# A change to a kernel

A Trainium2 kernel in raw Bass. Each change is traced through the code before it is run; then its result is given, and at the end why.

## The inputs

From the reference program:

~~~python
kernel_name = 'mk_flamingo_gated_d1_seqx_r2_4f3292'
~~~

The reference program's inputs, by name, type and shape:

~~~text
x: float32 [4, 1024, 1024]
ctx_2048: float32 [4, 1024, 1024]
g_xattn: float32 [1]
g_ffn: float32 [1]
L0_xattn_w: float32 [1024]
L0_xattn_u: float32 [1024]
L0_ffn_W0: float32 [4096, 1024]
L0_ffn_bias0: float32 [4096]
L0_ffn_W1: float32 [1024, 4096]
L0_ffn_bias1: float32 [1024]
~~~

## The kernel

This version passes the check below.

~~~python
from contextlib import ExitStack
import numpy as np
import concourse.bass as bass
from concourse import mybir
ALU = mybir.AluOpType
ACT = mybir.ActivationFunctionType
F32 = mybir.dt.float32
F16 = mybir.dt.float16
P = 128
B, L, H, N = 4, 1024, 1024, 4096
CB = H // P
TILES = L // P
HALF = 512
HT = HALF // P
UNITS = 2 * CB
NB = N // P
Q = 4
STEPS = NB // Q
assert STEPS == CB == 8 and TILES == 8
GROUPS1 = 2 * NB
GROUPS = GROUPS1 + 2 * CB
BANKS = 4
EPS = 1e-5
NEG_INF = -1e38
R_CAP = 60.0
W_SCALE = 1024.0
def groups_through(b, step):
    if step < STEPS:
        return GROUPS * b + 2 * Q * (step + 1)
    return GROUPS * b + GROUPS1 + 2 * (step - STEPS + 1)
def groups_through_0(v):
    if v < 2 * STEPS:
        return Q * (v + 1)
    return GROUPS1 + 2 * (v - 2 * STEPS + 1)
def build(nc, x, vT, g_xattn, g_ffn, w, u, w0, bias0, w1, bias1, out):
    x2_dram = nc.dram_tensor("x2_dram", (B, CB, P, TILES, P), F32).ap()
    parts_dram = nc.dram_tensor("parts_dram", (2 * STEPS, P, 2 * Q * 1024), F16).ap()
    x2_view = x2_dram.rearrange("b c p t h -> b t p c h")
    with ExitStack() as ctx:
        def sb(name, shape, dt=F32):
            return ctx.enter_context(nc.sbuf_tensor(name, shape, dt))
        def ps(name, shape, dt=F32):
            return ctx.enter_context(nc.psum_tensor(name, shape, dt))
        def sem(name):
            return ctx.enter_context(nc.semaphore(name))
        def sems(name, n=2):
            return [sem(f"{name}{i}") for i in range(n)]
        ident = sb("ident", [P, P])
        ident16 = sb("ident16", [P, P], F16)
        gates = sb("gates", [P, 2])
        tg = sb("tg", [P, 2])
        power = sb("power", [P, 1])
        w_u = sb("w_u", [P, 2, UNITS])
        b0 = sb("b0", [P, NB])
        b1 = sb("b1", [P, CB])
        xin = sb("xin", [P, 2, H])
        xres = sb("xres", [P, 2, H])
        xh = sb("xh", [P, H], F16)
        stats = sb("stats", [P, 2, 2, 6])
        mv = sb("mv", [P, 2, 2])
        rstd = sb("rstd", [P, 2, 2])
        K = sb("K", [P, UNITS, HALF])
        uV = sb("uV", [P, 2, HALF])
        uOE = sb("uOE", [P, 2, 2, HALF + 1])
        uA = sb("uA", [P, 2, HALF])
        uR = sb("uR", [P, 2, HALF])
        st_o = sb("st_o", [P, UNITS + CB])
        st_pq = sb("st_pq", [P, UNITS + CB, 2])
        XT = sb("XT", [P, CB, L], F16)
        DT = sb("DT", [P, NB, L], F16)
        stage = sb("stage", [P, 3, 1024])
        W = sb("W", [P, 2, 2, Q, 1024], F16)
        e16 = sb("e16", [P, 2, HALF], F16)
        xo = sb("xo", [P, 2, TILES, P])
        rings = [[stage[:, i, :] for i in range(3)] + [xo[:, i, :, :].rearrange("p t h -> p (t h)") for i in range(2)],
                 [stage[:, i, :] for i in range(3)]]
        def ring_slot(g):
            before = [k % 5 if k < NB else k % 3 for k in range(g)]
            slot = g % 5 if g < NB else g % 3
            return slot, before.count(slot)
        acc = [ps(f"acc{i}", [P, HALF]) for i in range(BANKS)]
        trA = ps("trA", [P, CB, P])
        trX = ps("trX", [P, CB, P], F16)
        trE = ps("trE", [P, HT, P], F16)
        s_const = sem("const_landed")
        s_tg = sem("tg_ready")
        s_pool0 = sem("pool_constants")
        s_dve0 = sem("dve_constants")
        x_landed, xr_landed, v_landed = sems("x_landed"), sems("xr_landed"), sems("v_landed")
        x2_stored, xo_landed, out_stored = sems("x2_stored"), sems("xo_landed"), sems("out_stored")
        wst_landed, w_landed, w_stored = sems("wst_landed", 5), sems("w_landed"), sems("w_stored")
        bn_done, mv_done, ve_done, rstd_done = (sems(n) for n in ("bn_done", "mv_done", "ve_done", "rstd_done"))
        xn_ready, kt_done, k_copied = sem("xn_ready"), sem("kt_done"), sem("k_copied")
        yt_done, x2_done, xh_ready = sem("yt_done"), sem("x2_done"), sem("xh_ready")
        xt_done, xt_copied = sem("xt_done"), sem("xt_copied")
        o_seeded, o_scanned, o_saved = sem("o_seeded"), sem("o_scanned"), sem("o_saved")
        d1_done, d2_done, z_raw, z_done = sem("d1_done"), sem("d2_done"), sem("z_raw"), sem("z_done")
        e2_done, a2_done, r_done = sem("e2_done"), sem("a2_done"), sem("r_done")
        ev_done, rv_done = sem("ev_done"), sem("rv_done")
        pq_seeded, q_scanned, p_scanned, pq_saved = (sem(n) for n in ("pq_seeded", "q_scanned", "p_scanned", "pq_saved"))
        den_done, num_done, rec_done, y_done = sem("den_done"), sem("num_done"), sem("rec_done"), sem("y_done")
        hi_done, ws_done, lo_done = sem("hi_done"), sem("ws_done"), sem("lo_done")
        mm_done, acc_drained = sem("mm_done"), sem("acc_drained")
        et_done, out_added = sem("et_done"), sem("out_added")
        block = ctx.enter_context(nc.Block())
        @block.sync
        def _(sp):
            def load_x(T, slot):
                if not (isinstance(T, int) and T < 2):
                    sp.wait_ge(kt_done, T - 1)
                sp.dma_start(xin[:, slot, :], x[T]).then_inc(x_landed[slot], 16)
            def load_xr(b, tile):
                slot, T = tile % 2, TILES * b + tile
                if not (isinstance(T, int) and T < 2):
                    sp.wait_ge(x2_stored[slot], 64 * b + 16 * (tile // 2))
                    sp.wait_ge(xh_ready, T - 1)
                sp.dma_start(xres[:, slot, :], x[T]).then_inc(xr_landed[slot], 16)
            def store_x2(b, tile):
                sp.wait_ge(x2_done, TILES * b + tile + 1)
                sp.dma_start(x2_view[b, tile], xres[:, tile % 2, :].rearrange("p (c h) -> p c h", c=CB))\
                    .then_inc(x2_stored[tile % 2], 16)
            def load_v(b, pair):
                for j in range(2):
                    if not (isinstance(b, int) and isinstance(pair, int) and b == 0 and pair == 0):
                        sp.wait_ge(y_done, UNITS * b + 2 * pair + j - 1)
                    sp.dma_start(uV[:, j, :], vT[b, 2 * pair + j]).then_inc(v_landed[j], 16)
            def load_piece(g):
                slot, n = ring_slot(g)
                if n:
                    last = g - 5 if g < NB else g - 3
                    sp.wait_ge(lo_done, NB if last < NB <= g else last + 1)
                src = w0[g] if g < NB else w1[g - NB]
                sp.dma_start(rings[g // NB][slot], src).then_inc(wst_landed[slot], 16)
            def store_piece(g):
                s = g // Q
                sp.wait_ge(lo_done, g + 1)
                sp.dma_start(parts_dram[s].rearrange("p (a q n) -> p a q n", a=2, q=Q)[:, :, g % Q, :],
                             W[:, s % 2, :, g % Q, :]).then_inc(w_stored[s % 2], 16)
            def turn_piece(g):
                ahead = 5 if g < NB else 3
                if g + ahead < (NB if g < NB else 2 * NB):
                    load_piece(g + ahead)
                store_piece(g)
            def load_parts(s, slot, groups):
                sp.wait_ge(mm_done, groups)
                sp.dma_start(W[:, slot, :, :, :].rearrange("p a q n -> p (a q n)"), parts_dram[s])\
                    .then_inc(w_landed[slot], 16)
            load_x(0, 0)
            load_x(1, 1)
            sp.dma_start(w_u[:, 0, 0:CB], w).then_inc(s_const, 16)
            sp.dma_start(w_u[:, 0, CB:UNITS], w).then_inc(s_const, 16)
            sp.dma_start(w_u[:, 1, 0:CB], u).then_inc(s_const, 16)
            sp.dma_start(w_u[:, 1, CB:UNITS], u).then_inc(s_const, 16)
            sp.dma_start(gates[:, 0:1], g_xattn).then_inc(s_const, 16)
            sp.dma_start(gates[:, 1:2], g_ffn).then_inc(s_const, 16)
            sp.dma_start(b0[:, :], bias0).then_inc(s_const, 16)
            sp.dma_start(b1[:, :], bias1).then_inc(s_const, 16)
            load_v(0, 0)
            load_x(2, 0)
            load_x(3, 1)
            load_xr(0, 0)
            load_xr(0, 1)
            for g in range(5):
                load_piece(g)
            for item in ("v1", 0, 1, "v2", 2, 3, 4, "v3", 5, 6, 7):
                if isinstance(item, int):
                    turn_piece(item)
                else:
                    load_v(0, int(item[1]))
            load_x(4, 0)
            load_x(5, 1)
            for T in range(HT):
                store_x2(0, T)
                if T + 2 < HT:
                    load_xr(0, T + 2)
            load_v(0, 4)
            load_x(6, 0)
            load_x(7, 1)
            load_xr(0, 4)
            load_xr(0, 5)
            for g in range(2 * Q, NB):
                if g in V_P1:
                    load_v(0, V_P1[g])
                turn_piece(g)
            load_x(8, 0)
            load_x(9, 1)
            for slot in range(2):
                sp.wait_ge(w_stored[slot], 16 * NB // 2)
            load_parts(0, 0, groups_through_0(STEPS - 2))
            for T in range(HT, TILES):
                store_x2(0, T)
                if T + 2 < TILES:
                    load_xr(0, T + 2)
            load_parts(1, 1, groups_through_0(STEPS - 1))
            for T in range(TILES + 2, 2 * TILES):
                load_x(T, T % 2)
            load_v(1, 0)
            load_xr(1, 0)
            load_xr(1, 1)
            for s in range(2, STEPS):
                load_parts(s, s % 2, groups_through_0(STEPS + s - 2))
                if s in (2, 4, 5, 7):
                    load_v(1, {2: 1, 4: 2, 5: 3, 7: 4}[s])
            for g in range(NB, NB + 3):
                load_piece(g)
            for g in range(NB, NB + Q):
                turn_piece(g)
            def store_out(b, s):
                sp.wait_ge(out_added, 2 * CB * b + 2 * (s + 1))
                sp.dma_start(out[b, s], xo[:, s % 2, :, :]).then_inc(out_stored[s % 2], 16)
            def second_product(b, pairs, split=False, front=True, more=True):
                for s in range(STEPS):
                    if s in pairs:
                        load_v(b + 1, pairs[s])
                    if not split and s + 1 < STEPS:
                        load_parts(STEPS + s + 1, (s + 1) % 2, groups_through(b, STEPS + s - 1))
                    if s + 1 == STEPS and more:
                        if split:
                            for slot in range(2):
                                sp.wait_ge(w_stored[slot], 16 * NB)
                        load_parts(0, 0, groups_through(b, 2 * STEPS - 2))
                    if not (isinstance(b, int) and b == 0 and s < 2):
                        sp.wait_ge(out_stored[s % 2], 64 * b + 16 * (s // 2))
                    if s == 0:
                        for i in range(2):
                            sp.wait_ge(x2_stored[i], 64 * (b + 1))
                    sp.dma_start(xo[:, s % 2, :, :], x2_dram[b, s]).then_inc(xo_landed[s % 2], 16)
                    if front:
                        store_x2(b + 1, s)
                        if s + 2 < TILES:
                            load_xr(b + 1, s + 2)
                    if split and s + 1 < STEPS:
                        for g in range(NB + Q * (s + 1), NB + Q * (s + 2)):
                            turn_piece(g)
                    if s >= 1:
                        store_out(b, s - 1)
            second_product(0, {0: 5, 1: 6, 2: 7}, split=True)
            def first_product(b, front=True):
                nb = b + 1
                def step(s, j):
                    load_parts(s + 1, (j + 1) % 2, GROUPS * b + 2 * Q * s)
                for s in range(HT):
                    if front:
                        load_x(TILES * nb + 2 * s, 0)
                        load_x(TILES * nb + 2 * s + 1, 1)
                    step(s, s % 2)
                    if front and s >= 1:
                        load_v(nb, s - 1)
                    if s == 0:
                        store_out(b - 1, STEPS - 1)
                if front:
                    load_xr(nb, 0)
                    load_xr(nb, 1)
                with sp.Fori(HT // 2, STEPS // 2) as p:
                    for j in range(2):
                        step(2 * p + j, j)
                        if front:
                            load_v(nb, 2 * p + j - 1)
            with sp.Fori(1, B - 1) as b:
                first_product(b)
                second_product(b, {0: 7})
            first_product(B - 1, front=False)
            second_product(B - 1, {}, front=False, more=False)
            store_out(B - 1, STEPS - 1)
            for slot in range(2):
                sp.wait_ge(out_stored[slot], 64 * B)
        @block.gpsimd
        def _(pool):
            nc.gpsimd.memset(ident[:, :], 0.0).then_inc(s_pool0, 1)
            nc.gpsimd.memset(power[:, :], -0.5).then_inc(s_pool0, 1)
            nc.gpsimd.memset(st_o[:, :], NEG_INF).then_inc(s_pool0, 1)
            nc.gpsimd.memset(st_pq[:, :, :], 0.0).then_inc(s_pool0, 1)
            pool.wait_ge(s_pool0, 4)
            nc.gpsimd.affine_select(out=ident[:, :], in_=ident[:, :], compare_op=ALU.not_equal, fill=1.0,
                                    base=0, pattern=[[-1, P]], channel_multiplier=1).then_inc(s_pool0, 1)
            pool.wait_ge(s_pool0, 5)
            nc.gpsimd.tensor_copy(ident16[:, :], ident[:, :]).then_inc(s_pool0, 1)
            def rstd_of(i, T):
                pool.wait_ge(ve_done[i], T + 1)
                nc.gpsimd.tensor_tensor(rstd[:, i, 1:2], rstd[:, i, 0:1], power[:, :], ALU.pow)\
                    .then_inc(rstd_done[i], 1)
            def products(b, pair):
                for j in range(2):
                    n = UNITS * b + 2 * pair + j
                    pool.wait_ge(e2_done, n + 1)
                    pool.wait_ge(v_landed[j], 16 * (CB * b + pair + 1))
                    pool.wait_ge(d2_done, n + 1)
                    pool.wait_ge(z_raw, n + 1)
                    pool.wait_ge(o_saved, n + 1)
                    nc.gpsimd.tensor_tensor(uOE[:, j, 0, 1:], uOE[:, j, 1, 1:], uV[:, j, :], ALU.mult)\
                        .then_inc(ev_done, 1)
                for j in range(2):
                    n = UNITS * b + 2 * pair + j
                    pool.wait_ge(r_done, n + 1)
                    pool.wait_ge(ev_done, n + 1)
                    nc.gpsimd.tensor_tensor(uV[:, j, :], uR[:, j, :], uV[:, j, :], ALU.mult)\
                        .then_inc(rv_done, 1)
            def lo_piece(g):
                pool.wait_ge(ws_done, g + 1)
                nc.gpsimd.tensor_tensor(W[:, (g // Q) % 2, 1, g % Q, :], rings[g // NB][ring_slot(g)[0]],
                                        W[:, (g // Q) % 2, 0, g % Q, :], ALU.subtract).then_inc(lo_done, 1)
            for T in range(HT):
                rstd_of(0, T)
            products(0, 0)
            for g in (0, 1):
                lo_piece(g)
            products(0, 1)
            for g in (2, 3, 4):
                lo_piece(g)
            products(0, 2)
            for g in (5, 6):
                lo_piece(g)
            products(0, 3)
            lo_piece(7)
            for T in range(HT):
                rstd_of(1, T)
            for T in range(HT, TILES):
                rstd_of(0, T)
            for s in range(STEPS):
                for q in range(Q):
                    if 1 <= s < STEPS - 1:
                        lo_piece(Q * (s + 1) + q)
                    if (s, q) in FRONT_P1:
                        products(0, FRONT_P1[s, q])
            for T in range(HT, TILES):
                rstd_of(1, T)
            for T in range(TILES, 2 * TILES):
                rstd_of(0, T)
            for pair in range(5):
                products(1, pair)
            for q in range(Q):
                lo_piece(NB + q)
            for s in range(STEPS):
                rstd_of(1, TILES + s)
                if s in FRONT_M0:
                    products(1, FRONT_M0[s])
                if s + 1 < STEPS:
                    for q in range(Q):
                        lo_piece(NB + Q * (s + 1) + q)
            with pool.Fori(1, B - 1) as b:
                for s in range(HT):
                    rstd_of(0, TILES * (b + 1) + 2 * s)
                    rstd_of(0, TILES * (b + 1) + 2 * s + 1)
                    if s >= 1:
                        products(b + 1, s - 1)
                with pool.Fori(HT - 1, CB - 1) as pair:
                    products(b + 1, pair)
                rstd_of(1, TILES * (b + 1))
                products(b + 1, CB - 1)
                with pool.Fori(1, TILES) as t:
                    rstd_of(1, TILES * (b + 1) + t)
        @block.scalar
        def _(act):
            act.wait_ge(s_const, 16 * 8)
            nc.scalar.activation(tg[:, :], gates[:, :], ACT.Tanh).then_inc(s_tg, 1)
            def copy_k(b, tile, first=False):
                act.wait_ge(kt_done, TILES * b + tile + 1)
                if not first:
                    act.wait_ge(yt_done, TILES * (b - 1) + (TILES if isinstance(tile, int) and tile >= HT else HT))
                h = tile // HT
                nc.scalar.activation(K[:, CB * h:CB * (h + 1), P * (tile % HT):P * (tile % HT + 1)],
                                     trA[:, :, :], ACT.Copy).then_inc(k_copied, 1)
            def copy_xt(b, tile):
                act.wait_ge(xt_done, TILES * b + tile + 1)
                nc.scalar.activation(XT[:, :, P * tile:P * (tile + 1)], trX[:, :, :], ACT.Copy)\
                    .then_inc(xt_copied, 1)
            def exps(b, pair):
                n = UNITS * b + 2 * pair
                for j in range(2):
                    act.wait_ge(d1_done, n + j + 1)
                    nc.scalar.activation(uOE[:, j, 1, 1:], uOE[:, j, 1, 1:], ACT.Exp).then_inc(e2_done, 1)
                for j in range(2):
                    act.wait_ge(d2_done, n + j + 1)
                    nc.scalar.activation(uA[:, j, :], uA[:, j, :], ACT.Exp).then_inc(a2_done, 1)
                for j in range(2):
                    act.wait_ge(z_done, n + j + 1)
                    nc.scalar.activation(uR[:, j, :], uR[:, j, :], ACT.Exp).then_inc(r_done, 1)
            def hi_piece(g):
                s = g // Q
                v = s if s < STEPS else s + STEPS
                slot, n = ring_slot(g)
                piece = rings[g // NB][slot]
                act.wait_ge(wst_landed[slot], 16 * (n + 1))
                if g % Q == 0 and v >= 2:
                    act.wait_ge(mm_done, groups_through_0(v - 2))
                    act.wait_ge(w_stored[s % 2], 16 * Q * (s // 2))
                nc.scalar.activation(W[:, s % 2, 0, g % Q, :], piece, ACT.Copy, scale=W_SCALE)\
                    .then_inc(hi_done, 1)
                act.wait_ge(hi_done, g + 1)
                nc.scalar.activation(piece, piece, ACT.Copy, scale=W_SCALE)\
                    .then_inc(ws_done, 1)
            def gelu(m, nb, half, bank):
                act.wait_ge(mm_done, m + 1)
                nc.scalar.activation(DT[:, nb, HALF * half:HALF * (half + 1)], acc[bank][:, :], ACT.Gelu,
                                     bias=b0[:, bass.ds(nb, 1)], scale=1.0 / W_SCALE).then_inc(acc_drained, 1)
            def round_e(b, s, half):
                act.wait_ge(mm_done, GROUPS * b + GROUPS1 + 2 * s + half + 1)
                if not (isinstance(b, int) and b == 0 and s == 0):
                    act.wait_ge(et_done, 2 * CB * b + 2 * s + half - 1)
                nc.scalar.activation(e16[:, half, :], acc[(2 * s + half) % BANKS][:, :], ACT.Identity,
                                     bias=b1[:, s:s + 1], scale=1.0 / W_SCALE).then_inc(acc_drained, 1)
            for T in range(HT):
                copy_k(0, T, first=True)
            exps(0, 0)
            for g in (0, 1):
                hi_piece(g)
            exps(0, 1)
            for g in (2, 3, 4):
                hi_piece(g)
            exps(0, 2)
            for g in (5, 6):
                hi_piece(g)
            exps(0, 3)
            hi_piece(7)
            for T in range(HT):
                copy_xt(0, T)
            for s in range(STEPS):
                for q in range(Q):
                    if s == 0:
                        copy_k(0, HT + q, first=True)
                    gelu(Q * s + q, Q * s + q, 0, q)
                    if 1 <= s < STEPS - 1:
                        hi_piece(Q * (s + 1) + q)
                    if (s, q) in FRONT_P1:
                        exps(0, FRONT_P1[s, q])
            for T in range(HT, TILES):
                copy_xt(0, T)
            for s in range(STEPS):
                for q in range(Q):
                    gelu(NB + Q * s + q, Q * s + q, 1, q)
                    if s < 2:
                        copy_k(1, Q * s + q)
                    if (s, q) in FRONT_P2:
                        exps(1, FRONT_P2[s, q])
                    if s == STEPS - 1:
                        hi_piece(NB + q)
            def second_product(b, pairs, split=False, front=True):
                for s in range(STEPS):
                    if s in pairs:
                        exps(b + 1, pairs[s])
                    if split and s + 1 < STEPS:
                        hi_piece(NB + Q * (s + 1))
                        hi_piece(NB + Q * (s + 1) + 1)
                    round_e(b, s, 0)
                    if front:
                        copy_xt(b + 1, s)
                    if split and s + 1 < STEPS:
                        hi_piece(NB + Q * (s + 1) + 2)
                        hi_piece(NB + Q * (s + 1) + 3)
                    round_e(b, s, 1)
            second_product(0, FRONT_M0, split=True)
            def first_product(b, front=True):
                def step(s, tiles, pair):
                    for q in range(Q):
                        for half in range(2):
                            i = 2 * q + half
                            gelu(GROUPS * b + 2 * Q * s + i, Q * s + q, half, i % BANKS)
                            if i in (1, 2) and tiles is not None:
                                copy_k(b + 1, tiles + i - 1)
                            if i == 3 and pair is not None:
                                exps(b + 1, pair)
                for s in range(HT):
                    step(s, 2 * s if front else None, s - 1 if front and s else None)
                with act.Fori(HT, STEPS) as s:
                    step(s, None, s - 1 if front else None)
            with act.Fori(1, B - 1) as b:
                first_product(b)
                second_product(b, {0: CB - 1})
            first_product(B - 1, front=False)
            second_product(B - 1, {}, front=False)
        @block.vector
        def _(dve):
            def norm_stats(i, b, tile, src, normalised):
                T = TILES * b + tile
                first = isinstance(T, int) and T == 0
                if not first:
                    dve.wait_ge(normalised, T)
                    dve.wait_ge(mv_done[i], T)
                both = 2 * T + 2 if isinstance(T, int) else dve.to_reg(2 * T + 2)
                for h in range(2):
                    nc.vector.bn_stats(stats[:, i, h, :], src[:, 512 * h:512 * (h + 1)]).then_inc(bn_done[i], 1)
                dve.wait_ge(s_pool0, 6)
                dve.wait_ge(bn_done[i], both)
                nc.vector.bn_aggr(mv[:, i, :], stats[:, i, :, :].rearrange("p h k -> p (h k)"))\
                    .then_inc(mv_done[i], 1)
                dve.wait_ge(mv_done[i], T + 1)
                nc.vector.tensor_scalar(rstd[:, i, 0:1], mv[:, i, 1:2], EPS, None, ALU.add).then_inc(ve_done[i], 1)
            def normalise(i, b, tile, out, src, sem):
                dve.wait_ge(rstd_done[i], TILES * b + tile + 1)
                nc.vector.tensor_scalar(out, src, mv[:, i, 0:1], rstd[:, i, 1:2], ALU.subtract, ALU.mult)\
                    .then_inc(sem, 1)
            def norm_k(b, tile):
                slot = tile % 2
                dve.wait_ge(x_landed[slot], 16 * (HT * b + tile // 2 + 1))
                norm_stats(0, b, tile, xin[:, slot, :], xn_ready)
                normalise(0, b, tile, xin[:, slot, :], xin[:, slot, :], xn_ready)
            def residual(b, tile):
                slot = tile % 2
                dve.wait_ge(yt_done, TILES * b + tile + 1)
                dve.wait_ge(xr_landed[slot], 16 * (HT * b + tile // 2 + 1))
                nc.vector.scalar_tensor_tensor(
                    xres[:, slot, :], trA[:, :, :].rearrange("p c h -> p (c h)"), tg[:, 0:1],
                    xres[:, slot, :], ALU.mult, ALU.add).then_inc(x2_done, 1)
                dve.wait_ge(x2_done, TILES * b + tile + 1)
                norm_stats(1, b, tile, xres[:, slot, :], xh_ready)
            def norm_x2(b, tile):
                if not (isinstance(b, int) and b == 0 and tile == 0):
                    dve.wait_ge(xt_done, TILES * b + tile)
                normalise(1, b, tile, xh[:, :], xres[:, tile % 2, :], xh_ready)
            def units(b, pair):
                n = UNITS * b + 2 * pair
                first = isinstance(n, int) and n == 0
                u = [2 * pair + j for j in range(2)]
                k = [K[:, u[j], :] for j in range(2)]
                before = [[uOE[:, j, i, 0:HALF] for i in range(2)] for j in range(2)]
                now = [[uOE[:, j, i, 1:] for i in range(2)] for j in range(2)]
                for j in range(2):
                    if not first:
                        dve.wait_ge(y_done, n + j - 1)
                        dve.wait_ge(o_saved, n + j - 1)
                    nc.vector.tensor_copy(uOE[:, j, 0, 0:1], st_o[:, bass.ds(u[j], 1)]).then_inc(o_seeded, 1)
                for j in range(2):
                    nc.vector.tensor_tensor_scan(now[j][0], w_u[:, 0, bass.ds(u[j], 1)].to_broadcast([P, HALF]),
                                                 k[j], st_o[:, bass.ds(u[j], 1)], ALU.add, ALU.max)\
                        .then_inc(o_scanned, 1)
                for j in range(2):
                    dve.wait_ge(o_scanned, n + j + 1)
                    nc.vector.tensor_tensor(now[j][1], k[j], now[j][0], ALU.subtract).then_inc(d1_done, 1)
                for j in range(2):
                    dve.wait_ge(o_seeded, n + j + 1)
                    nc.vector.scalar_tensor_tensor(uA[:, j, :], before[j][0], w_u[:, 0, bass.ds(u[j], 1)],
                                                   now[j][0], ALU.add, ALU.subtract).then_inc(d2_done, 1)
                for j in range(2):
                    nc.vector.scalar_tensor_tensor(uR[:, j, :], k[j], w_u[:, 1, bass.ds(u[j], 1)],
                                                   before[j][0], ALU.add, ALU.subtract).then_inc(z_raw, 1)
                for j in range(2):
                    nc.vector.tensor_copy(st_o[:, bass.ds(u[j] + CB, 1)], uOE[:, j, 0, HALF:]).then_inc(o_saved, 1)
                for j in range(2):
                    dve.wait_ge(z_raw, n + j + 1)
                    nc.vector.tensor_scalar(uR[:, j, :], uR[:, j, :], R_CAP, None, ALU.min).then_inc(z_done, 1)
                for j in range(2):
                    dve.wait_ge(d2_done, n + j + 1)
                    if not first:
                        dve.wait_ge(pq_saved, n + j - 1)
                    nc.vector.tensor_copy(uOE[:, j, :, 0], st_pq[:, u[j], :]).then_inc(pq_seeded, 1)
                for j in range(2):
                    dve.wait_ge(a2_done, n + j + 1)
                    dve.wait_ge(ev_done, n + j + 1)
                    nc.vector.tensor_tensor_scan(now[j][1], uA[:, j, :], now[j][1],
                                                 st_pq[:, u[j], 1:2], ALU.mult, ALU.add).then_inc(q_scanned, 1)
                for j in range(2):
                    nc.vector.tensor_tensor_scan(now[j][0], uA[:, j, :], now[j][0],
                                                 st_pq[:, u[j], 0:1], ALU.mult, ALU.add).then_inc(p_scanned, 1)
                for j in range(2):
                    dve.wait_ge(rv_done, n + j + 1)
                    dve.wait_ge(pq_seeded, n + j + 1)
                    dve.wait_ge(q_scanned, n + j + 1)
                    nc.vector.tensor_tensor(uR[:, j, :], uR[:, j, :], before[j][1], ALU.add).then_inc(den_done, 1)
                for j in range(2):
                    dve.wait_ge(p_scanned, n + j + 1)
                    nc.vector.tensor_tensor(uV[:, j, :], uV[:, j, :], before[j][0], ALU.add).then_inc(num_done, 1)
                for j in range(2):
                    nc.vector.tensor_copy(st_pq[:, u[j] + CB, :], uOE[:, j, :, HALF]).then_inc(pq_saved, 1)
                for j in range(2):
                    dve.wait_ge(den_done, n + j + 1)
                    nc.vector.reciprocal(uR[:, j, :], uR[:, j, :]).then_inc(rec_done, 1)
                for j in range(2):
                    dve.wait_ge(rec_done, n + j + 1)
                    dve.wait_ge(num_done, n + j + 1)
                    nc.vector.tensor_tensor(k[j], uV[:, j, :], uR[:, j, :], ALU.mult).then_inc(y_done, 1)
            def add_out(b, s, half):
                dve.wait_ge(et_done, 2 * CB * b + 2 * s + half + 1)
                dve.wait_ge(xo_landed[s % 2], 16 * (CB // 2 * b + s // 2 + 1))
                o = xo[:, s % 2, HT * half:HT * (half + 1), :].rearrange("p t h -> p (t h)")
                nc.vector.scalar_tensor_tensor(o, trE[:, :, :].rearrange("p t h -> p (t h)"), tg[:, 1:2], o,
                                               ALU.mult, ALU.add).then_inc(out_added, 1)
            def posts(b, tiles):
                for t in tiles:
                    residual(b, t)
                    norm_x2(b, t)
            for t in range(HT):
                norm_k(0, t)
            dve.wait_ge(s_const, 16 * 8)
            dve.wait_ge(s_pool0, 6)
            dve.wait_ge(k_copied, HT)
            for pair in range(HT):
                units(0, pair)
            dve.wait_ge(s_tg, 1)
            posts(0, range(HT))
            for t in range(HT, TILES):
                norm_k(0, t)
            dve.wait_ge(k_copied, TILES)
            for pair in range(HT, 2 * HT):
                units(0, pair)
            posts(0, range(HT, TILES))
            for t in range(TILES):
                norm_k(1, t)
            dve.wait_ge(k_copied, 2 * TILES)
            for pair in range(5):
                units(1, pair)
            def second_product(b, pairs, front=True):
                for s in range(STEPS):
                    if front:
                        residual(b + 1, s)
                    if s >= 1:
                        add_out(b, s - 1, 1)
                    if front:
                        norm_x2(b + 1, s)
                    if s in pairs:
                        units(b + 1, pairs[s])
                    add_out(b, s, 0)
            second_product(0, FRONT_M0)
            def first_product(b, front=True):
                if not front:
                    add_out(b - 1, STEPS - 1, 1)
                    return
                for s in range(HT):
                    norm_k(b + 1, 2 * s)
                    if s == 0:
                        add_out(b - 1, STEPS - 1, 1)
                    norm_k(b + 1, 2 * s + 1)
                    if s >= 1:
                        if s == 1:
                            dve.wait_ge(k_copied, TILES * (b + 1) + HT)
                        units(b + 1, s - 1)
                with dve.Fori(HT - 1, CB - 1) as pair:
                    dve.wait_ge(k_copied, TILES * (b + 2))
                    units(b + 1, pair)
            with dve.Fori(1, B - 1) as b:
                first_product(b)
                second_product(b, {0: CB - 1})
            first_product(B - 1, front=False)
            second_product(B - 1, {}, front=False)
            add_out(B - 1, STEPS - 1, 1)
        @block.tensor
        def _(pe):
            def transpose_k(b, tile, slot):
                T = TILES * b + tile
                pe.wait_ge(xn_ready, T + 1)
                if not (isinstance(T, int) and T == 0):
                    pe.wait_ge(k_copied, T)
                    if not (isinstance(b, int) and b == 0 and tile < HT):
                        pe.wait_ge(x2_done, HT if isinstance(b, int) and b == 0 else TILES * b)
                for c in range(CB):
                    mm = nc.tensor.transpose(trA[:, c, :], xin[:, slot, P * c:P * (c + 1)], ident[:, :])
                mm.then_inc(kt_done, 1)
            def transpose_y(b, tile):
                T = TILES * b + tile
                h = tile // HT
                pe.wait_ge(y_done, UNITS * b + CB * (h + 1))
                pe.wait_ge(k_copied, HT if isinstance(T, int) and T < HT else TILES * (b + 1))
                if not (isinstance(T, int) and T == 0):
                    pe.wait_ge(x2_done, T)
                for c in range(CB):
                    mm = nc.tensor.transpose(trA[:, c, :], K[:, CB * h + c, P * (tile % HT):P * (tile % HT + 1)],
                                             ident[:, :])
                mm.then_inc(yt_done, 1)
            def transpose_x2(b, tile):
                T = TILES * b + tile
                pe.wait_ge(xh_ready, T + 1)
                if not (isinstance(T, int) and T == 0):
                    pe.wait_ge(xt_copied, T)
                for c in range(CB):
                    mm = nc.tensor.transpose(trX[:, c, :], xh[:, P * c:P * (c + 1)], ident16[:, :])
                mm.then_inc(xt_done, 1)
            def transpose_e(b, s, half):
                n = 2 * CB * b + 2 * s + half
                pe.wait_ge(acc_drained, GROUPS * b + GROUPS1 + 2 * s + half + 1)
                if not (isinstance(n, int) and n == 0):
                    pe.wait_ge(out_added, n)
                for t in range(HT):
                    mm = nc.tensor.transpose(trE[:, t, :], e16[:, half, P * t:P * (t + 1)], ident16[:, :])
                mm.then_inc(et_done, 1)
            def group1(m, slot, q, half, bank):
                if not (isinstance(m, int) and m < BANKS):
                    pe.wait_ge(acc_drained, m - BANKS + 1)
                for c in range(CB):
                    for part in range(2):
                        mm = nc.tensor.matmul(acc[bank][:, :], W[:, slot, part, q, P * c:P * (c + 1)],
                                              XT[:, c, HALF * half:HALF * (half + 1)],
                                              start=(c == 0 and part == 0), stop=(c == CB - 1 and part == 1))
                mm.then_inc(mm_done, 1)
            def second_product(b, front=True):
                for s in range(STEPS):
                    slot = s % 2
                    split = isinstance(b, int) and b == 0
                    if not split:
                        pe.wait_ge(w_landed[slot], 16 * (Q + CB * (b - 1) + Q + s // 2 + 1))
                    for half in range(2):
                        m = GROUPS * b + GROUPS1 + 2 * s + half
                        bank = (2 * s + half) % BANKS
                        if front and half == 0:
                            transpose_y(b + 1, s)
                        pe.wait_ge(acc_drained, m - BANKS + 1)
                        if front and half == 1:
                            transpose_x2(b + 1, s)
                        for q in range(Q):
                            if split and half == 0:
                                pe.wait_ge(lo_done, NB + Q * s + q + 1)
                            if s == 0 and half == 0 and q == Q - 1:
                                pe.wait_ge(acc_drained, GROUPS * b + GROUPS1)
                            for c in range(CB):
                                nb = CB * q + c
                                for part in range(2):
                                    mm = nc.tensor.matmul(
                                        acc[bank][:, :], W[:, slot, part, q, P * c:P * (c + 1)],
                                        DT[:, nb, HALF * half:HALF * (half + 1)],
                                        start=(nb == 0 and part == 0), stop=(nb == NB - 1 and part == 1))
                            if q == 0 and (s, half) != (0, 0):
                                transpose_e(b, *((s, 0) if half else (s - 1, 1)))
                        mm.then_inc(mm_done, 1)
            pe.wait_ge(s_pool0, 6)
            for t in range(HT):
                transpose_k(0, t, t % 2)
            posts = [("y", 0), ("y", 1), ("x", 0), ("y", 2), ("x", 1), ("y", 3), ("x", 2), ("x", 3)]
            for what, t in posts:
                (transpose_y if what == "y" else transpose_x2)(0, t)
            pe.wait_ge(xt_copied, HT)
            for s in range(2):
                for q in range(Q):
                    pe.wait_ge(lo_done, Q * s + q + 1)
                    group1(Q * s + q, s, q, 0, q)
                    if s == 0:
                        transpose_k(0, HT + q, q % 2)
            with pe.Fori(1, STEPS // 2) as p:
                for slot in range(2):
                    for q in range(Q):
                        m = 2 * Q * p + Q * slot + q
                        pe.wait_ge(lo_done, m + 1)
                        group1(m, slot, q, 0, q)
            for what, t in posts:
                (transpose_y if what == "y" else transpose_x2)(0, HT + t)
            pe.wait_ge(xt_copied, TILES)
            for s in range(2):
                pe.wait_ge(w_landed[s], 16)
                for q in range(Q):
                    group1(NB + Q * s + q, s, q, 1, q)
                    transpose_k(1, Q * s + q, q % 2)
            with pe.Fori(1, STEPS // 2) as p:
                for slot in range(2):
                    pe.wait_ge(w_landed[slot], 16 * p + 16)
                    for q in range(Q):
                        group1(NB + 2 * Q * p + Q * slot + q, slot, q, 1, q)
            second_product(0)
            def first_product(b, front=True):
                pe.wait_ge(xt_copied, TILES * (b + 1))
                def pair_of_steps(p, tiles, pending=False):
                    for slot in range(2):
                        pe.wait_ge(w_landed[slot], 16 * (Q + CB * (b - 1) + p + 1))
                        for i in range(2 * Q):
                            m = GROUPS * b + 4 * Q * p + 2 * Q * slot + i
                            group1(m, slot, i // 2, i % 2, i % BANKS)
                            if pending and slot == 0 and i == 0:
                                transpose_e(b - 1, STEPS - 1, 1)
                            if tiles and i in (1, 2):
                                transpose_k(b + 1, 4 * p + 2 * slot + i - 1, i - 1)
                pair_of_steps(0, front, pending=True)
                pair_of_steps(1, front)
                with pe.Fori(2, STEPS // 2) as p:
                    pair_of_steps(p, False)
            with pe.Fori(1, B - 1) as b:
                first_product(b)
                second_product(b)
            first_product(B - 1, front=False)
            second_product(B - 1, front=False)
            transpose_e(B - 1, STEPS - 1, 1)
V_P1 = {12: 5, 18: 6, 23: 7}
FRONT_P1 = {(0, 3): 4, (2, 1): 5, (3, 3): 6, (5, 0): 7}
FRONT_P2 = {(1, 3): 0, (3, 0): 1, (4, 2): 2, (6, 0): 3, (7, 2): 4}
FRONT_M0 = {0: 5, 1: 6, 2: 7}
def kernel(x, ctx_2048, g_xattn, g_ffn, L0_xattn_w, L0_xattn_u, L0_ffn_W0, L0_ffn_bias0, L0_ffn_W1,
           L0_ffn_bias1):
    import concourse.bacc as bacc
    from concourse.bass_utils import run_bass_kernel_spmd
    def blocks(v, n):
        return np.asarray(v).reshape(n, P).T
    arrays = {
        "x": np.asarray(x).reshape(B * TILES, P, H),
        "vT": np.asarray(ctx_2048).reshape(B, 2, HALF, CB, P).transpose(0, 1, 3, 4, 2).reshape(B, UNITS, P, HALF),
        "g_xattn": np.broadcast_to(np.asarray(g_xattn).reshape(1, 1), (P, 1)),
        "g_ffn": np.broadcast_to(np.asarray(g_ffn).reshape(1, 1), (P, 1)),
        "w": blocks(L0_xattn_w, CB),
        "u": blocks(L0_xattn_u, CB),
        "w0": np.asarray(L0_ffn_W0).reshape(NB, P, CB, P).transpose(0, 3, 2, 1).reshape(NB, P, 1024),
        "bias0": blocks(L0_ffn_bias0, NB),
        "w1": np.asarray(L0_ffn_W1).reshape(CB, P, Q, CB, P).transpose(0, 2, 4, 3, 1).reshape(NB, P, 1024),
        "bias1": blocks(L0_ffn_bias1, CB),
    }
    arrays = {n: np.ascontiguousarray(a) for n, a in arrays.items()}
    nc = bacc.Bacc("TRN2", target_bir_lowering=False, num_devices=1)
    args = {n: nc.dram_tensor(f"{n}_in", a.shape, mybir.dt.from_np(a.dtype), kind="ExternalInput").ap()
            for n, a in arrays.items()}
    out = nc.dram_tensor("out", (B, CB, P, TILES, P), F32, kind="ExternalOutput").ap()
    build(nc, **args, out=out)
    r = run_bass_kernel_spmd(nc, [{f"{n}_in": a for n, a in arrays.items()}], core_ids=[0])
    return r.results[0]["out"].transpose(0, 3, 2, 1, 4).reshape(B, L, H)
~~~

## The check

Each version is built for the chip and then run in the instruction-level simulator with its race detector on. The run must end, and the outputs must be finite and agree with the reference within bounds. A version can fail by a data race, a semaphore race, a deadlock, NaN or inf, wrong values, a read of memory that it has not written, or a refusal by the build. The simulator fills memory that was never written with NaN and refuses most reads of bytes that still belong to an earlier tile. The race detector takes semaphore waits and drains, with what follows from them, as order. Queue order serves between TensorE's matmuls and transposes, except in the row-tile case below; on another engine it does not order a compute instruction's write after an earlier compute instruction's read, whatever the distance. It also counts as data races, when nothing orders them, two engines on one PSUM bank and 32-partition quadrant, reads included; two matmuls from different row tiles of one tiling mode into one bank and quadrant; and two Pool instructions in which different Q7 cores both read or both write the same 16 partitions, the cores being counted from each operand's start partition. A wait on an engine's compute instruction covers its earlier compute instructions. Most reads of SBUF or PSUM bytes last written under another tensor's name are refused, padding included.

## Change 1, to the kernel above

~~~diff
--- before.py
+++ after.py
@@ -78,6 +78,8 @@
             before = [k % 5 if k < NB else k % 3 for k in range(g)]
             slot = g % 5 if g < NB else g % 3
             return slot, before.count(slot)
+        def x_tile(T, slot):
+            return xres[:, slot, :] if isinstance(T, int) and 2 <= T < HT else xin[:, slot, :]
         acc = [ps(f"acc{i}", [P, HALF]) for i in range(BANKS)]
         trA = ps("trA", [P, CB, P])
         trX = ps("trX", [P, CB, P], F16)
@@ -85,7 +87,6 @@
         s_const = sem("const_landed")
         s_tg = sem("tg_ready")
         s_pool0 = sem("pool_constants")
-        s_dve0 = sem("dve_constants")
         x_landed, xr_landed, v_landed = sems("x_landed"), sems("xr_landed"), sems("v_landed")
         x2_stored, xo_landed, out_stored = sems("x2_stored"), sems("xo_landed"), sems("out_stored")
         wst_landed, w_landed, w_stored = sems("wst_landed", 5), sems("w_landed"), sems("w_stored")
@@ -99,19 +100,21 @@
         ev_done, rv_done = sem("ev_done"), sem("rv_done")
         pq_seeded, q_scanned, p_scanned, pq_saved = (sem(n) for n in ("pq_seeded", "q_scanned", "p_scanned", "pq_saved"))
         den_done, num_done, rec_done, y_done = sem("den_done"), sem("num_done"), sem("rec_done"), sem("y_done")
-        hi_done, ws_done, lo_done = sem("hi_done"), sem("ws_done"), sem("lo_done")
+        hi_done, lo_done = sem("hi_done"), sem("lo_done")
         mm_done, acc_drained = sem("mm_done"), sem("acc_drained")
         et_done, out_added = sem("et_done"), sem("out_added")
         block = ctx.enter_context(nc.Block())
         @block.sync
         def _(sp):
             def load_x(T, slot):
-                if not (isinstance(T, int) and T < 2):
-                    sp.wait_ge(kt_done, T - 1)
-                sp.dma_start(xin[:, slot, :], x[T]).then_inc(x_landed[slot], 16)
+                if not (isinstance(T, int) and T < HT):
+                    sp.wait_ge(kt_done, T - HT + 1 if isinstance(T, int) and T < HT + 2 else T - 1)
+                sp.dma_start(x_tile(T, slot), x[T]).then_inc(x_landed[slot], 16)
             def load_xr(b, tile):
                 slot, T = tile % 2, TILES * b + tile
-                if not (isinstance(T, int) and T < 2):
+                if isinstance(T, int) and T < 2:
+                    sp.wait_ge(kt_done, T + 3)
+                else:
                     sp.wait_ge(x2_stored[slot], 64 * b + 16 * (tile // 2))
                     sp.wait_ge(xh_ready, T - 1)
                 sp.dma_start(xres[:, slot, :], x[T]).then_inc(xr_landed[slot], 16)
@@ -145,8 +148,9 @@
                 sp.wait_ge(mm_done, groups)
                 sp.dma_start(W[:, slot, :, :, :].rearrange("p a q n -> p (a q n)"), parts_dram[s])\
                     .then_inc(w_landed[slot], 16)
-            load_x(0, 0)
-            load_x(1, 1)
+            for T in range(HT):
+                load_x(T, T % 2)
+            load_v(0, 0)
             sp.dma_start(w_u[:, 0, 0:CB], w).then_inc(s_const, 16)
             sp.dma_start(w_u[:, 0, CB:UNITS], w).then_inc(s_const, 16)
             sp.dma_start(w_u[:, 1, 0:CB], u).then_inc(s_const, 16)
@@ -155,9 +159,8 @@
             sp.dma_start(gates[:, 1:2], g_ffn).then_inc(s_const, 16)
             sp.dma_start(b0[:, :], bias0).then_inc(s_const, 16)
             sp.dma_start(b1[:, :], bias1).then_inc(s_const, 16)
-            load_v(0, 0)
-            load_x(2, 0)
-            load_x(3, 1)
+            load_x(4, 0)
+            load_x(5, 1)
             load_xr(0, 0)
             load_xr(0, 1)
             for g in range(5):
@@ -167,8 +170,6 @@
                     turn_piece(item)
                 else:
                     load_v(0, int(item[1]))
-            load_x(4, 0)
-            load_x(5, 1)
             for T in range(HT):
                 store_x2(0, T)
                 if T + 2 < HT:
@@ -280,6 +281,7 @@
                 nc.gpsimd.tensor_tensor(rstd[:, i, 1:2], rstd[:, i, 0:1], power[:, :], ALU.pow)\
                     .then_inc(rstd_done[i], 1)
             def products(b, pair):
+                before = [[uOE[:, j, i, 0:HALF] for i in range(2)] for j in range(2)]
                 for j in range(2):
                     n = UNITS * b + 2 * pair + j
                     pool.wait_ge(e2_done, n + 1)
@@ -295,8 +297,16 @@
                     pool.wait_ge(ev_done, n + 1)
                     nc.gpsimd.tensor_tensor(uV[:, j, :], uR[:, j, :], uV[:, j, :], ALU.mult)\
                         .then_inc(rv_done, 1)
+                    pool.wait_ge(rv_done, n + 1)
+                    pool.wait_ge(pq_seeded, n + 1)
+                    pool.wait_ge(q_scanned, n + 1)
+                    nc.gpsimd.tensor_tensor(uR[:, j, :], uR[:, j, :], before[j][1], ALU.add).then_inc(den_done, 1)
+                for j in range(2):
+                    n = UNITS * b + 2 * pair + j
+                    pool.wait_ge(p_scanned, n + 1)
+                    nc.gpsimd.tensor_tensor(uV[:, j, :], uV[:, j, :], before[j][0], ALU.add).then_inc(num_done, 1)
             def lo_piece(g):
-                pool.wait_ge(ws_done, g + 1)
+                pool.wait_ge(hi_done, g + 1)
                 nc.gpsimd.tensor_tensor(W[:, (g // Q) % 2, 1, g % Q, :], rings[g // NB][ring_slot(g)[0]],
                                         W[:, (g // Q) % 2, 0, g % Q, :], ALU.subtract).then_inc(lo_done, 1)
             for T in range(HT):
@@ -386,9 +396,6 @@
                     act.wait_ge(w_stored[s % 2], 16 * Q * (s // 2))
                 nc.scalar.activation(W[:, s % 2, 0, g % Q, :], piece, ACT.Copy, scale=W_SCALE)\
                     .then_inc(hi_done, 1)
-                act.wait_ge(hi_done, g + 1)
-                nc.scalar.activation(piece, piece, ACT.Copy, scale=W_SCALE)\
-                    .then_inc(ws_done, 1)
             def gelu(m, nb, half, bank):
                 act.wait_ge(mm_done, m + 1)
                 nc.scalar.activation(DT[:, nb, HALF * half:HALF * (half + 1)], acc[bank][:, :], ACT.Gelu,
@@ -492,8 +499,9 @@
             def norm_k(b, tile):
                 slot = tile % 2
                 dve.wait_ge(x_landed[slot], 16 * (HT * b + tile // 2 + 1))
-                norm_stats(0, b, tile, xin[:, slot, :], xn_ready)
-                normalise(0, b, tile, xin[:, slot, :], xin[:, slot, :], xn_ready)
+                at = x_tile(TILES * b + tile, slot)
+                norm_stats(0, b, tile, at, xn_ready)
+                normalise(0, b, tile, at, at, xn_ready)
             def residual(b, tile):
                 slot = tile % 2
                 dve.wait_ge(yt_done, TILES * b + tile + 1)
@@ -552,14 +560,7 @@
                     nc.vector.tensor_tensor_scan(now[j][0], uA[:, j, :], now[j][0],
                                                  st_pq[:, u[j], 0:1], ALU.mult, ALU.add).then_inc(p_scanned, 1)
                 for j in range(2):
-                    dve.wait_ge(rv_done, n + j + 1)
-                    dve.wait_ge(pq_seeded, n + j + 1)
-                    dve.wait_ge(q_scanned, n + j + 1)
-                    nc.vector.tensor_tensor(uR[:, j, :], uR[:, j, :], before[j][1], ALU.add).then_inc(den_done, 1)
-                for j in range(2):
                     dve.wait_ge(p_scanned, n + j + 1)
-                    nc.vector.tensor_tensor(uV[:, j, :], uV[:, j, :], before[j][0], ALU.add).then_inc(num_done, 1)
-                for j in range(2):
                     nc.vector.tensor_copy(st_pq[:, u[j] + CB, :], uOE[:, j, :, HALF]).then_inc(pq_saved, 1)
                 for j in range(2):
                     dve.wait_ge(den_done, n + j + 1)
@@ -642,7 +643,7 @@
                     if not (isinstance(b, int) and b == 0 and tile < HT):
                         pe.wait_ge(x2_done, HT if isinstance(b, int) and b == 0 else TILES * b)
                 for c in range(CB):
-                    mm = nc.tensor.transpose(trA[:, c, :], xin[:, slot, P * c:P * (c + 1)], ident[:, :])
+                    mm = nc.tensor.transpose(trA[:, c, :], x_tile(T, slot)[:, P * c:P * (c + 1)], ident[:, :])
                 mm.then_inc(kt_done, 1)
             def transpose_y(b, tile):
                 T = TILES * b + tile
~~~

### Trace

1. The hunks in order:
   - `x_tile(T, slot)` is added: T = 2, 3 live in `xres`, all others in `xin`.
   - The semaphores `s_dve0` and `ws_done` are removed.
   - `load_x` has no wait for T < 4. T = 4, 5 wait for `kt_done` 1, 2, and later T wait for T-1.
   - `load_xr(0, 0/1)` waits for `kt_done` 3 / 4.
   - The SP start issues four x loads, then `load_v(0, 0)`. Loads 4 and 5 come early, and their later copies are removed.
   - Pool `products` takes over the den and num additions (`uR`, `uV`, `uOE`).
   - `lo_piece` waits on `hi_done`.
   - `hi_piece` loses the in-place scaling of the ring piece.
   - `norm_k` and `transpose_k` address through `x_tile`.
   - Vector `units` loses the den and num additions and the den addition's waits.

2. Buffers of the x loads. T=0 goes to xin[0], T=1 to xin[1], T=2 to xres[0], T=3 to xres[1]. `norm_k(0, 2)` and `transpose_k(0, 2, 0)` both use `x_tile(2, 0)`, which is xres[0], so names agree. T=4 overwrites xin[0] after `kt_done` >= 1, when the transpose of T=0 is over. T=5 waits for 2, T=6 for 5 (T=4 transposed), T=7 for 6. Could `load_xr(0, 0)` overwrite x tile 2 too early? It waits for `kt_done` 3, which is the transpose of T=2. Slot 1 waits for 4. The buffers close.

3. Is the queue order able to lock? SP waits for `kt_done` 1, 2, 3, 4. PE produces those from `xn_ready` 1..4 and `k_copied` 0..3, and ACT copies K as its first work after `s_const`. All eight constant loads precede `load_x(4, 0)`. Pool issues `rstd_of(0, 0..3)` first after its constants. There is no cycle. In the loops T is symbolic or at least 8, so the wait is T-1 as before.

4. Semaphores of the x loads. `load_x(0, 0)` and `load_x(2, 0)` both end in `.then_inc(x_landed[slot], 16)` with slot 0, and neither now has a wait. The reader is `dve.wait_ge(x_landed[slot], 16 * (HT * b + tile // 2 + 1))`, which for tile 0 is `x_landed[0] >= 16`. Can that wait be met without tile 0 having landed? The Trainium skill's DMA page says that a DMA posts its 16 as separate increments from engines that finish independently, that completion is not FIFO per issuing engine, and that two DMAs in flight on one semaphore can fill each other's count. Twelve increments from load 0 and four from load 2 make 16 with part of xin[0] still stale. Nothing between the two issues waits for load 0. The same holds on `x_landed[1]` for T=1 and T=3.

5. In the code before the change, `load_x(2, 0)` waited for `kt_done` >= 1. That follows `xn_ready` 1, which follows the wait at 16, so load 0 had landed in full before load 2 was issued. The diff removes exactly that chain.

6. A further instance is `load_x(4, 0)`, which waits only for `kt_done` 1. Load 2 may still be in flight, and `norm_k(0, 2)` waits for `x_landed[0] >= 32`. The possible increments are 16 from T=0, 16 from T=2 and 16 from T=4, so 32 can also be met by T=4's share. Later loads: T=6 waits for `kt_done` 5, so T=4 was consumed, and T=8 waits for 7. Those are single in flight. The fault is confined to the start, but it is the first wait on Vector.

7. Pool `products`. For j=0 den waits for `rv_done` n+1, `pq_seeded` n+1 and `q_scanned` n+1. Vector's q scan needs `a2_done` and `ev_done` for each j, and Pool issued both ev products before its second loop. Vector's seed needs `d2_done` and its own `pq_saved`. ACT's `a2_done` and `r_done` come from the same `exps` call. Nothing there needs a later Pool instruction, so no lock arises.

8. Hazards of the moved additions. den reads `uOE[:, j, 1, 0:HALF]`: column 0 is covered by `pq_seeded`, the rest by `q_scanned`. num reads plane 0 after `p_scanned`, with the seed already waited for. Does the next pair overwrite `uOE` too soon? Its first write waits for `y_done` n+j-1. The y of the previous pair's same j waited for `num_done`, and its reciprocal waited for `den_done`, so Pool's reads are ordered through that chain. `load_v` waits for the same `y_done`. Vector's save to `st_pq` still has `p_scanned`. All operands are SBUF, legal for Pool.

9. Ring pieces. `hi_piece` reads the piece and increments `hi_done`, `lo_piece` waits for `hi_done` g+1, and the reload waits for `lo_done`. The piece and W are ordered.

10. Values of the pieces. hi is fp16(1024·w), written with `scale=W_SCALE`. The removed lines turned the piece itself into 1024·w. Now `lo_piece` computes the raw ring value minus hi: w - 1024·w = -1023·w. Is w scaled elsewhere? The `arrays` entries `w0` and `w1` are only reshaped and transposed. The product of hi + lo is then about w, and `gelu` and `round_e` multiply by 1/1024, so both FFN products come out about 1024 times too small. The output differs unless the FFN gate is negligible. The gate's value is not printed.

11. Ranking. The shared `x_landed` counts are a semaphore race at the first x wait of Vector, present in the dependency structure on every schedule. The same gap leaves the read of xin[0] unordered with its DMA, but the cause is a wait that different increments can meet. The lost scaling is also certain, but shows only when outputs are compared at the end. The forecast is a semaphore race, with wrong values behind it.

Verdict before the run: it fails with a semaphore race (chance of passing: 2 in 100).

### Result

The version failed with a semaphore race.

~~~text
SemaphoreRace: DVE (I-3357) waits for semaphore $103 x_landed0 >= 16, which can be met by SP (I-52) (incremented it to 16) and also by SP (I-54) (incremented it to 32): on hardware the wait may pass after either.
~~~

## Trying a fix

Step 4 found it: Vector's wait `x_landed0 >= 16` is the message's $103, and SP's I-52 and I-54 are the slot 0 loads of T=0 and T=2. Step 6's shared count needs the same separation. Step 10's lost scaling must be restored too.

~~~diff
--- before.py
+++ after.py
@@ -81,4 +81,6 @@
         def x_tile(T, slot):
             return xres[:, slot, :] if isinstance(T, int) and 2 <= T < HT else xin[:, slot, :]
+        def x_sem(T, slot):
+            return x_early[slot] if isinstance(T, int) and 2 <= T < HT else x_landed[slot]
         acc = [ps(f"acc{i}", [P, HALF]) for i in range(BANKS)]
         trA = ps("trA", [P, CB, P])
@@ -89,4 +91,5 @@
         s_pool0 = sem("pool_constants")
         x_landed, xr_landed, v_landed = sems("x_landed"), sems("xr_landed"), sems("v_landed")
+        x_early = sems("x_early")
         x2_stored, xo_landed, out_stored = sems("x2_stored"), sems("xo_landed"), sems("out_stored")
         wst_landed, w_landed, w_stored = sems("wst_landed", 5), sems("w_landed"), sems("w_stored")
@@ -101,5 +104,5 @@
         pq_seeded, q_scanned, p_scanned, pq_saved = (sem(n) for n in ("pq_seeded", "q_scanned", "p_scanned", "pq_saved"))
         den_done, num_done, rec_done, y_done = sem("den_done"), sem("num_done"), sem("rec_done"), sem("y_done")
-        hi_done, lo_done = sem("hi_done"), sem("lo_done")
+        hi_done, ws_done, lo_done = sem("hi_done"), sem("ws_done"), sem("lo_done")
         mm_done, acc_drained = sem("mm_done"), sem("acc_drained")
         et_done, out_added = sem("et_done"), sem("out_added")
@@ -110,5 +113,5 @@
                 if not (isinstance(T, int) and T < HT):
                     sp.wait_ge(kt_done, T - HT + 1 if isinstance(T, int) and T < HT + 2 else T - 1)
-                sp.dma_start(x_tile(T, slot), x[T]).then_inc(x_landed[slot], 16)
+                sp.dma_start(x_tile(T, slot), x[T]).then_inc(x_sem(T, slot), 16)
             def load_xr(b, tile):
                 slot, T = tile % 2, TILES * b + tile
@@ -307,5 +310,5 @@
                     nc.gpsimd.tensor_tensor(uV[:, j, :], uV[:, j, :], before[j][0], ALU.add).then_inc(num_done, 1)
             def lo_piece(g):
-                pool.wait_ge(hi_done, g + 1)
+                pool.wait_ge(ws_done, g + 1)
                 nc.gpsimd.tensor_tensor(W[:, (g // Q) % 2, 1, g % Q, :], rings[g // NB][ring_slot(g)[0]],
                                         W[:, (g // Q) % 2, 0, g % Q, :], ALU.subtract).then_inc(lo_done, 1)
@@ -397,4 +400,7 @@
                 nc.scalar.activation(W[:, s % 2, 0, g % Q, :], piece, ACT.Copy, scale=W_SCALE)\
                     .then_inc(hi_done, 1)
+                act.wait_ge(hi_done, g + 1)
+                nc.scalar.activation(piece, piece, ACT.Copy, scale=W_SCALE)\
+                    .then_inc(ws_done, 1)
             def gelu(m, nb, half, bank):
                 act.wait_ge(mm_done, m + 1)
@@ -499,6 +505,8 @@
             def norm_k(b, tile):
                 slot = tile % 2
-                dve.wait_ge(x_landed[slot], 16 * (HT * b + tile // 2 + 1))
-                at = x_tile(TILES * b + tile, slot)
+                T = TILES * b + tile
+                loads = 1 if isinstance(T, int) and T < HT else HT * b + tile // 2
+                dve.wait_ge(x_sem(T, slot), 16 * loads)
+                at = x_tile(T, slot)
                 norm_stats(0, b, tile, at, xn_ready)
                 normalise(0, b, tile, at, at, xn_ready)
~~~

T=2 and T=3 count on `x_early`, so each early wait has one possible source. T=4 and T=5 start after T=0 and T=1 were consumed; their count is 32, and T=8 reaches 64. The restored scaling makes lo equal 1024·w minus hi. The new risk is the shifted count in the loops. A hidden fault could remain in the additions moved to Pool, though their waits cover the reads and writes. Chance of passing: 88 in 100.

The patched version passed the check.

The run confirms the patched version as a whole, though not on a chip. The patch cures the fault: `x_early` gives T=2 and T=3 counts of their own and adds no wait to SP. It gives up one part of the change, ScalarE's dropped in-place scaling with `ws_done`. The prefetch and the additions moved to Pool stay. No run tested the scaling hunk alone; it rests on step 10's arithmetic.

## Why change 1 failed

The deciding rule is in the Trainium skill's DMA page: each DMA posts its 16 as separate increments, and two DMAs in flight on one semaphore can fill each other's count. Before the change, `load_x(2, 0)` waited for `kt_done` >= 1, which follows the full count of T=0. A chip could be harmed too: that page reports stale partitions from such sharing.

The trace in hindsight. Step 4 decided it, with step 5 naming the lost protection: T - 1 = 1 for T=2. Steps 4 and 5 hold. Step 3 slips in calling the K copies ACT's first work after `s_const`, since the `Tanh` of the gates comes first, which changes nothing in its argument.

Step 6's second instance, the wait at 32 that T=4 can help to meet, follows from the code, but the message names only the wait at 16. Step 10's -1023·w stands on recounting, and the patched version scales the piece again. That fault's effect on the outputs was not run, and the gate's value is not printed. The failing result does not test steps 7 and 8; the patched version keeps the moved additions and passed.

To carry over. When a change drops or loosens the wait before a DMA in order to prefetch, check for each wait on a completion semaphore that every DMA which increments it but is not counted by that wait is ordered after the wait, or after the full count of the DMAs that the wait counts, even where they write different buffers. DMAs that are all counted by one wait for their total may be in flight together, as the eight constant loads are under `act.wait_ge(s_const, 16 * 8)`.
